# A change to a kernel

A Trainium2 kernel in Tile for eight cores. Each change is traced through the code before it is run; then its result is given, and at the end why.

## The inputs

From the reference program:

~~~python
kernel_name = 'mk_adaln_ffn_d1_seqx_r4_720240'
~~~

The reference program's inputs, by name, type and shape, before any split over the cores:

~~~text
x: bfloat16 [8, 256, 512]
cond_2048: bfloat16 [8, 512]
L0_cond_Wq: bfloat16 [256, 256]
L0_cond_Wk: bfloat16 [256, 256]
L0_cond_Wv: bfloat16 [256, 256]
L0_cond_b: bfloat16 [1]
L0_ffn_w1: bfloat16 [2048, 512]
L0_ffn_b1: bfloat16 [2048]
L0_ffn_ln_g: bfloat16 [2048]
L0_ffn_ln_b: bfloat16 [2048]
L0_ffn_w2: bfloat16 [512, 2048]
L0_ffn_b2: bfloat16 [512]
~~~

## The kernel

This version passes the check below.

~~~python
import contextlib
from concourse import bass, mybir
from concourse.kernels.custom_comms.mesh import tile_mesh_allgather_device
AF = mybir.ActivationFunctionType
ALU = mybir.AluOpType
AX = mybir.AxisListType
BF = mybir.dt.bfloat16
F32 = mybir.dt.float32
F16 = mybir.dt.float16
I16 = mybir.dt.int16
ENG = mybir.EngineType
NCORE = 8
RG = [list(range(NCORE))]
C = 256
T = 512
INNER = 2048
EPS = 1e-5
QFLOOR = 1e-5 * (1e-5 ** 0.5)
BOUND = 78.0
F16_MAGIC = 1536.0
NG = 4
R, J = 64, 2
W, D = INNER // J, T // J
def input_shard_spec():
    s = ("core_a", "core_b", "hbm")
    return {
        "x": (s, None, None),
        "cond_2048": (s, None),
        "L0_ffn_w1": (s, None),
        "L0_ffn_w2": (None, s),
    }
def kernel(tc, ins, outs):
    nc = tc.nc
    V, S, G, PE = nc.vector, nc.scalar, nc.gpsimd, nc.tensor
    out = outs[0]
    x, mask = ins["x"], ins["cond_2048"]
    with contextlib.ExitStack() as st:
        cp = st.enter_context(tc.sbuf_pool(name="const", bufs=1))
        wp = st.enter_context(tc.sbuf_pool(name="work", bufs=2))
        ps_s = st.enter_context(tc.psum_pool(name="ps_s", bufs=2))
        ps_av = st.enter_context(tc.psum_pool(name="ps_av", bufs=1))
        ps_m = st.enter_context(tc.psum_pool(name="ps_m", bufs=3))
        st.enter_context(tc.manual_schedule(engines={ENG.PE, ENG.Activation, ENG.DVE, ENG.Pool}))
        GUARDED = {ENG.PE, ENG.Activation, ENG.DVE, ENG.Pool, ENG.SP}
        cache = {}
        def tile(name, shape, dt):
            if name not in cache:
                cache[name] = cp.tile(shape, dt, name=name)
            return cache[name]
        def misc(shape, dt, name):
            return ps_m.tile(shape, dt, name=name, tag="misc")
        wq = {n: tile("w_" + n, [128, 2, C], BF) for n in ("Wq", "Wk", "Wv")}
        xs = tile("xs", [128, 2, T], BF)
        w1s = tile("w1s", [128, 2, T], BF)
        w2s = tile("w2s", [128, 4, 256], BF)
        mrow = tile("mrow", [4, 128], BF)
        def load_w(e, n, ob):
            e.dma_start(out=wq[n][:, ob], in_=ins["L0_cond_" + n][ob * 128:(ob + 1) * 128, :])
        load_w(nc.sync, "Wk", 0)
        load_w(nc.scalar, "Wq", 0)
        for a in range(2):
            (nc.sync, nc.scalar)[a].dma_start(out=xs[:, a], in_=x[0, a * 128:(a + 1) * 128, :])
        nc.sync.dma_start(out=w1s[:], in_=ins["L0_ffn_w1"].rearrange("(a p) t -> p a t", p=128))
        nc.sync.dma_start(out=wq["Wv"][:], in_=ins["L0_cond_Wv"].rearrange("(a p) c -> p a c", p=128))
        nc.sync.dma_start(out=mrow[:], in_=mask.rearrange("o (a p) -> (o a) p", p=128))
        load_w(nc.scalar, "Wq", 1)
        load_w(nc.scalar, "Wk", 1)
        nc.sync.dma_start(out=w2s[:], in_=ins["L0_ffn_w2"].rearrange("(a p) t -> p a t", p=128))
        ident = tile("ident", [128, 128], BF)
        identf = tile("identf", [128, 128], F32)
        ident16 = tile("ident16", [128, 128], F16)
        ones = tile("ones", [128, 128], F32)
        warm = tile("warm", [128, T], BF)
        nhalf = tile("nhalf", [128, 1], F32)
        onesb = tile("onesb", [128, 1], BF)
        nmagic = tile("nmagic", [128, 1], F32)
        magic = tile("magic", [128, 1], F32)
        bsum = tile("bsum", [128, 128], F32)
        swap = tile("swap", [128, 128], F32)
        wTq = tile("wTq", [128, 2, C], BF)
        wTk = tile("wTk", [128, 2, C], BF)
        hmask = tile("hmask", [128, 8], F32)
        wTv = tile("wTv", [128, 2, C], BF)
        vaug = tile("vaug", [128, 4, 16, 32], BF)
        V.memset(warm[:], 0.0)
        G.memset(ones[:], 1.0)
        G.affine_select(identf[:], ones[:], pattern=[[-1, 128]], compare_op=ALU.is_equal,
                        fill=0.0, base=0, channel_multiplier=1)
        V.tensor_copy(ident[:], identf[:])
        V.tensor_reduce(hmask[:], identf[:].rearrange("p (h d) -> p h d", d=16), AX.X, ALU.add)
        G.memset(vaug[:].rearrange("p a b c -> p (a b c)"), 0.0)
        G.memset(nhalf[:], -0.5)
        G.memset(onesb[:], 1.0)
        G.memset(nmagic[:], -F16_MAGIC)
        G.memset(magic[:], F16_MAGIC)
        G.tensor_copy(ident16[:], identf[:])
        bv = bsum[:].rearrange("p (j r) -> p j r", j=J)
        G.tensor_tensor(bv, identf[:, 0:R].unsqueeze(1).to_broadcast([128, J, R]),
                        identf[:, R:2 * R].unsqueeze(1).to_broadcast([128, J, R]), ALU.add)
        G.tensor_tensor(swap[:], bsum[:], identf[:], ALU.subtract)
        wps = ps_s.tile([128, 2, T], F32, name="sc", tag="sc")
        def warm_up(n):
            for i in range(n):
                PE.matmul(wps[:, 0], warm[:, :128], warm[:], start=True, stop=True)
        def w_transposed(n, ob, dst, evac):
            p = misc([128, 2, 128], BF, "wT_ps")
            for cb in range(2):
                PE.transpose(p[:, cb], wq[n][:, ob, cb * 128:(cb + 1) * 128], ident[:])
            evac(dst[:, :, ob * 128:(ob + 1) * 128], p[:])
        QT = tile("QT", [128, 2, T], BF)
        KT = tile("KT", [128, 2, T], BF)
        KZ = tile("KZ", [128, 16, T], BF)
        def proj(hg, w, dst):
            p = misc([128, T], F32, "pj_ps")
            for kc in range(2):
                PE.matmul(p[:], w[:, kc, hg * 128:(hg + 1) * 128], xs[:, kc], start=kc == 0, stop=kc == 1)
            return lambda evac: evac(dst[:, hg], p[:]), p[:]
        escale = [tile(f"escale{hg}", [128, 1], F32) for hg in range(2)]
        hscale = [tile(f"hscale{hg}", [128, 8], F32) for hg in range(2)]
        def bound(hg, k_ps=None, q_ps=None):
            mq, mk = tile(f"mq{hg}", [128, 1], F32), tile(f"mk{hg}", [128, 1], F32)
            V.tensor_reduce(mk[:], KT[:, hg] if k_ps is None else k_ps, AX.X, ALU.max, apply_absolute_value=True)
            V.tensor_reduce(mq[:], QT[:, hg] if q_ps is None else q_ps, AX.X, ALU.max, apply_absolute_value=True)
            V.tensor_tensor(mq[:], mq[:], mk[:], ALU.mult)
        def bound_scale(hg):
            p = misc([128, 8], F32, "bd_ps")
            PE.matmul(p[:], cache[f"mq{hg}"][:].to_broadcast([128, 128]), hmask[:], start=True, stop=True)
            V.tensor_reduce(cache[f"mk{hg}"][:], p[:], AX.X, ALU.max)
            V.tensor_scalar(escale[hg][:], cache[f"mk{hg}"][:], 4.0 * BOUND, 0.25, ALU.is_le, ALU.mult)
            V.tensor_scalar(hscale[hg][:], hmask[:], escale[hg][:], 4.0, ALU.mult, ALU.mult)
        def k_heads(E, *hs):
            for h in hs:
                E.tensor_scalar(KZ[:, h], KT[:, h // 8], hscale[h // 8][:, h % 8:h % 8 + 1], None, ALU.mult)
        mcol = tile("mcol", [128, 4], F32)
        def mask_column():
            p = misc([128, 4], BF, "mcol_ps")
            PE.transpose(p[:], mrow[:], ident[:4, :4])
            V.tensor_copy(mcol[:], p[:])
            V.tensor_copy(vaug[:, :, :, 16:17], mcol[:].unsqueeze(2).unsqueeze(3).to_broadcast([128, 4, 16, 1]))
        msum = tile("msum", [128, 2], F32)
        def all_masked():
            p = misc([128, 4], F32, "ms_ps")
            PE.matmul(p[:], ones[:], mcol[:], start=True, stop=True)
            V.tensor_reduce(msum[:, 0:1], p[:], AX.X, ALU.add)
            V.tensor_scalar(msum[:, 1:2], msum[:, 0:1], 0.0, None, ALU.is_le)
            V.tensor_scalar(msum[:, 0:1], msum[:, 0:1], 0.0, None, ALU.is_gt)
            V.tensor_scalar(vaug[:, 3, :, 16:17], vaug[:, 3, :, 16:17], msum[:, 1:2], None, ALU.add)
        def vproj(tt):
            p = misc([128, C], F32, "v_ps")
            for kc in range(2):
                PE.matmul(p[:], xs[:, kc, tt * 128:(tt + 1) * 128], wTv[:, kc], start=kc == 0, stop=kc == 1)
            V.tensor_scalar(vaug[:, tt, :, 0:16], p[:].rearrange("p (h d) -> p h d", d=16),
                            mcol[:, tt:tt + 1], None, ALU.mult)
        W1T = tile("W1T", [128, 8, 4, 256], BF)
        W2T = tile("W2T", [128, 8, 2, T], BF)
        asum = [tile(f"asum{i}", [128, 1], F32) for i in range(2)]
        asums = [tile(f"asums{i}", [128, 8, 1], F32) for i in range(2)]
        wmean = [tile(f"wmean{i}", [128, 1], F32) for i in range(2)]
        wm127 = [tile(f"wm127{i}", [128, 1], F32) for i in range(2)]
        thr = [tile(f"thr{i}", [128, 1], F32) for i in range(2)]
        nthr = [tile(f"nthr{i}", [128, 1], F32) for i in range(2)]
        oall = [tile(f"oall{g}", [128, 8, D], BF) for g in range(NG)]
        shared = [a[:] for a in asums] + [W1T[:], W2T[:]] + [o[:] for o in oall]
        exchange = contextlib.ExitStack()
        ccs = []
        def open_exchange():
            ccs.append(exchange.enter_context(tc.collective(replica_groups=RG, shared_outs=shared, sems=len(shared))))
        def share(i, dst, src):
            ccs[0].remote_dma_broadcast_einops(dst, src, remote_sem=ccs[0].sems[i], repeat="R p f -> S p R f")
        def arrived(i):
            ccs[0].wait_inc(ccs[0].sems[i], 16, acquire=[shared[i]])
        def weight_sum(i, w, E):
            wf = w[:].rearrange("p a b -> p (a b)")
            if E is V:
                V.tensor_reduce(asum[i][:], wf, AX.X, ALU.add, apply_absolute_value=True)
            else:
                S.activation(tile("tern1", [128, 1024], BF)[:], wf, AF.Abs, accum_out=asum[i][:])
            share(i, asums[i][:], asum[i][:])
        def weight_means(i):
            p = misc([128, 8], F32, "as_ps")
            PE.matmul(p[:], ones[:], asums[i][:, :, 0], start=True, stop=True)
            m = wmean[i]
            V.tensor_reduce(m[:], p[:], AX.X, ALU.add)
            V.tensor_scalar(m[:], m[:], 1.0 / (INNER * T), 1e-5, ALU.mult, ALU.max)
            V.tensor_scalar(thr[i][:], m[:], 0.5, None, ALU.mult)
            V.tensor_scalar(nthr[i][:], m[:], -0.5, None, ALU.mult)
            V.tensor_scalar(wm127[i][:], m[:], 1.0 / 127.0, None, ALU.mult)
        def ternary(i, w):
            pos = wp.tile([128, 1024], BF, name="pos")
            neg = wp.tile([128, 1024], BF, name="neg")
            tern = tile(f"tern{i}", [128, 1024], BF)
            wf = w[:].rearrange("p a b -> p (a b)")
            V.tensor_scalar(pos[:], wf, thr[i][:], None, ALU.is_gt)
            V.tensor_scalar(neg[:], wf, nthr[i][:], None, ALU.is_lt)
            V.tensor_tensor(tern[:], pos[:], neg[:], ALU.subtract)
        def ternary_T(i, nb):
            p = misc([128, 1024], BF, "tern_ps")
            tv = cache[f"tern{i}"][:].rearrange("p (a b) -> p a b", a=nb)
            nk = 1024 // nb // 128
            pv = p[:].rearrange("p (k b) -> p k b", k=nk)
            for a in range(nb):
                for k in range(nk):
                    PE.transpose(pv[:, k, a * 128:(a + 1) * 128], tv[:, a, k * 128:(k + 1) * 128], ident[:])
            V.tensor_copy(tile(f"mine{i}", [128, 1024], BF)[:], p[:])
        def weights_send(i):
            share(2 + i, (W1T, W2T)[i][:].rearrange("p r k c -> p r (k c)"), cache[f"mine{i}"][:])
        def late(out_ap, in_ap):
            nc.sync.dma_start(out=out_ap, in_=in_ap)
        b1 = tile("b1", [128, INNER], BF)
        lng = tile("lng", [128, W], BF)
        lnb = tile("lnb", [128, W], BF)
        xr = tile("xr", [128, NG, D], BF)
        br = tile("br", [128, D], BF)
        xb = tile("xb", [128, NG, D], F32)
        def late_loads():
            late(b1[:], ins["L0_ffn_b1"][:].unsqueeze(0).to_broadcast([128, INNER]))
            for t, n in ((lng, "L0_ffn_ln_g"), (lnb, "L0_ffn_ln_b")):
                for j in range(J):
                    late(t[j * R:(j + 1) * R, :], ins[n][j * W:(j + 1) * W].unsqueeze(0).to_broadcast([R, W]))
            for j in range(J):
                sl, dl = slice(j * R, (j + 1) * R), slice(j * D, (j + 1) * D)
                late(xr[sl], x[0].rearrange("(g r) t -> r g t", r=R)[:, :, dl])
                late(br[sl], ins["L0_ffn_b2"][dl].unsqueeze(0).to_broadcast([R, D]))
            late(mbc[:], mask[0:1, :].to_broadcast([128, T]))
            late(bcol[:], ins["L0_cond_b"][:].unsqueeze(0).to_broadcast([128, 1]))
        mbc = tile("mbc", [128, T], BF)
        bcol = tile("bcol", [128, 1], BF)
        def residual():
            G.tensor_tensor(xb[:], xr[:], br[:].unsqueeze(1).to_broadcast([128, NG, D]), ALU.add)
        steps = [(sg, kt, hp) for sg in range(4) for kt in range(4) for hp in range(2)]
        scs, avs, pts = {}, {}, {}
        def scores(n):
            if n >= len(steps):
                return
            sg, kt, hp = steps[n]
            scs[n] = ps_s.tile([128, 2, T], F32, name="sc", tag="sc")
            for hh in range(2):
                h = sg * 4 + hp + 2 * hh
                if n == 0:
                    PE.matmul(scs[n][:, hh], KT[h * 16:h * 16 + 16, 0, :128], QT[h * 16:h * 16 + 16, 0, :],
                              start=True, stop=True)
                else:
                    PE.matmul(scs[n][:, hh], KZ[:, h, kt * 128:(kt + 1) * 128], QT[:, h // 8, :],
                              start=True, stop=True)
        def exp(n):
            pts[n] = wp.tile([128, 2, T], BF, name="pt", bufs=4)
            S.activation(pts[n][:], scs.pop(n)[:], AF.Exp, scale=escale[0][:] if n == 0 else 0.25)
        def values(n):
            sg, kt, hp = steps[n]
            if (kt, hp) == (0, 0):
                avs[sg] = ps_av.tile([128, 4, 4, 32], F32, name="av", tag="av")
            pt = pts.pop(n)
            for hh in range(2):
                h = hp + 2 * hh
                for qt in range(4):
                    PE.matmul(avs[sg][:, qt, h, :], pt[:, hh, qt * 128:(qt + 1) * 128], vaug[:, kt, sg * 4 + h, :],
                              start=(kt == 0 and h == 0 and qt == 0), stop=kt == 3, skip_group_check=True)
        def col(g, name):
            return tile(f"{name}{g}", [128, 1], F32)[:]
        recs = tile("recs", [128, NG, 4, 4, 1], F32)
        def normalize(g):
            p = avs[g]
            yT = tile(f"yT{g}", [128, 4, R], BF)
            rec = recs[:, g]
            V.reciprocal(rec, p[:, :, :, 16:17])
            V.tensor_tensor(yT[:].rearrange("p q (h d) -> p q h d", d=16), p[:, :, :, 0:16],
                            rec.to_broadcast([128, 4, 4, 16]), ALU.mult)
        def quant(qs, amax):
            V.tensor_scalar(qs, amax, QFLOOR, 1.0 / 127.0, ALU.max, ALU.mult)
            V.reciprocal(qs, qs)
        ycs = {}
        def rows(g):
            yc = misc([128, T], BF, "yc_ps")
            for qt in range(4):
                for j in range(J):
                    PE.transpose(yc[j * R:(j + 1) * R, qt * 128:(qt + 1) * 128], cache[f"yT{g}"][:, qt], ident[:])
            V.tensor_reduce(col(g, "am"), yc[:], AX.X, ALU.max, apply_absolute_value=True)
            quant(col(g, "qs"), col(g, "am"))
            ycs[g] = yc
        def squares(g):
            yT = cache[f"yT{g}"]
            G.tensor_tensor(tile(f"ysq{g}", [128, 4, R], BF)[:], yT[:], yT[:], ALU.mult)
        qbs = {}
        def row_sums(g):
            p = qbs[g] = misc([128, R + 1], F32, "qb_ps")
            for qt in range(4):
                for j in range(J):
                    PE.matmul(p[j * R:(j + 1) * R, R:], cache[f"ysq{g}"][:, qt], onesb[:], start=qt == 0, stop=qt == 3)
        def quantize(g):
            row_sums(g)
            qb = qbs[g]
            PE.matmul(qb[:, :R], col(g, "qs")[:R].to_broadcast([R, 128]), identf[:R, :R], start=True, stop=True)
            yi = wp.tile([128, 4, R], I16, name="yi")
            V.tensor_tensor(yi[:], cache[f"yT{g}"][:], qb[:, :R].unsqueeze(1).to_broadcast([128, 4, R]), ALU.mult)
            V.tensor_scalar(col(g, "dq"), qb[:, R:], 1.0 / T, EPS, ALU.mult, ALU.add)
            G.tensor_tensor(col(g, "dq"), col(g, "dq"), nhalf[:], ALU.pow)
            V.tensor_copy(tile(f"xq{g}", [128, 4, R], BF)[:], yi[:])
        def dequant(dq, amax, k, E=V):
            E.tensor_scalar(dq, dq, amax, 1e-5, ALU.mult, ALU.max)
            E.tensor_scalar(dq, dq, wm127[k][:], None, ALU.mult)
        def scale1(g):
            dequant(col(g, "dq"), col(g, "am"), 0)
            V.reciprocal(col(g, "rdq"), col(g, "dq"))
            V.tensor_scalar(tile(f"dg{g}", [128, R], BF)[:], ident[:, :R], col(g, "rdq"), None, ALU.mult)
            V.tensor_scalar(col(g, "hd"), col(g, "dq"), 0.5, None, ALU.mult)
        f1ps = {}
        def ffn1(g, c, ks, wide=False):
            if (g, c) not in f1ps:
                if wide:
                    f1ps[g, c] = ps_s.tile([128, 512], F32, name="f1_ps", tag="sc")[:]
                else:
                    f1ps[g, c] = misc([128, 512], F32, "f1_ps")[:]
            p = f1ps[g, c]
            for k in ks:
                for j in range(J):
                    c0 = j * W + c * 512
                    if k < 4:
                        lhsT, rhs = cache[f"xq{g}"][:, k], W1T[:, c0 // 256:c0 // 256 + 2, k, :]
                    else:
                        lhsT, rhs = cache[f"dg{g}"][:], b1[:, c0:c0 + 512]
                    PE.matmul(p[j * R:(j + 1) * R], lhsT, rhs, start=k == 0, stop=k == 4)
        ths = {}
        def tanh(g, c):
            p = f1ps[g, c]
            th = wp.tile([128, 512], BF, name="th", bufs=3)
            S.activation(th[:], p, AF.Tanh, scale=col(g, "hd"))
            ths[g, c] = th
        def umul(g, c):
            V.scalar_tensor_tensor(tile(f"u{g}{c}", [128, 512], BF)[:], ths[g, c][:], 1.0, f1ps[g, c],
                                   ALU.add, ALU.mult)
        def gelu_table():
            S.activation(tile("gt", [128, 1], F32)[:], nhalf[:], AF.Gelu)
        def sums(g, c):
            return tile(f"sm{g}{c}", [128, 2], F32)[:]
        def gpart(g, c):
            return tile(f"g{g}{c}", [128, 512], BF)[:]
        def gelu(g, *cs):
            for c in cs or (0, 1):
                S.activation(gpart(g, c), cache[f"u{g}{c}"][:], AF.Gelu, scale=col(g, "hd"),
                             accum_out=sums(g, c)[:, 0:1])
        def gelu_sq(g, *cs):
            for c in cs or (0, 1):
                S.activation(tile(f"jb{g}", [128, W], BF)[:, :512], gpart(g, c), AF.Square,
                             accum_out=sums(g, c)[:, 1:2])
        def row_stats(g):
            for c in range(2):
                V.scalar_tensor_tensor(tile(f"jb{g}", [128, W], BF)[:, :512], gpart(g, c), 1.0, gpart(g, c),
                                       ALU.mult, ALU.mult, accum_out=sums(g, c)[:, 1:2])
        def ln_stats(g):
            p = misc([128, 2], F32, "xs_ps")
            for c in range(2):
                PE.matmul(p[:], bsum[:], sums(g, c), start=c == 0, stop=c == 1)
            nmu, e2, var = col(g, "nmu"), col(g, "e2"), col(g, "var")
            V.tensor_scalar(nmu, p[:, 0:1], -1.0 / INNER, None, ALU.mult)
            V.tensor_scalar(e2, p[:, 1:2], 1.0 / INNER, EPS, ALU.mult, ALU.add)
            V.scalar_tensor_tensor(var, nmu, nmu, e2, ALU.mult, ALU.subtract, reverse1=True)
            G.tensor_tensor(var, var, nhalf[:], ALU.pow)
        def ln_norm(g):
            hn = tile(f"hn{g}", [128, W], BF)
            for c in range(2):
                V.tensor_scalar(hn[:, c * 512:(c + 1) * 512], gpart(g, c), col(g, "nmu"), col(g, "var"),
                                ALU.add, ALU.mult)
        def ln_gain(g, E):
            E.tensor_tensor(cache[f"hn{g}"][:], cache[f"hn{g}"][:], lng[:], ALU.mult)
        def ln_bias(g, E):
            E.tensor_tensor(cache[f"hn{g}"][:], cache[f"hn{g}"][:], lnb[:], ALU.add)
        def absmax(g):
            V.tensor_reduce(col(g, "a2"), cache[f"hn{g}"][:], AX.X, ALU.max, apply_absolute_value=True)
        def amax(g):
            p = misc([128, 1], F32, "am_ps")
            PE.matmul(p[:], swap[:], col(g, "a2"), start=True, stop=True)
            V.tensor_scalar(col(g, "am2"), p[:], col(g, "a2"), None, ALU.max)
            quant(col(g, "q2"), col(g, "am2"))
        def hn_sq(g):
            S.activation(tile(f"jb{g}", [128, W], BF)[:], cache[f"hn{g}"][:], AF.Square, accum_out=col(g, "s2"))
        def scale2_pool(g):
            p = misc([128, 1], F32, "xs_ps")
            PE.matmul(p[:], bsum[:], col(g, "s2"), start=True, stop=True)
            V.tensor_scalar(col(g, "d2"), p[:], 1.0 / INNER, EPS, ALU.mult, ALU.add)
            G.tensor_tensor(col(g, "d2"), col(g, "d2"), nhalf[:], ALU.pow)
        def scale2(g, E=G):
            dequant(col(g, "d2"), col(g, "am2"), 1, E)
        NB = W // 128
        HB = NB // 2
        def hq(g, E=None):
            for c in range(2):
                dst, src = tile(f"hq{g}{c}", [128, 512], F16)[:], cache[f"hn{g}"][:, c * 512:(c + 1) * 512]
                if E is S:
                    S.activation(dst, src, AF.Identity, scale=col(g, "q2"), bias=magic[:])
                else:
                    V.tensor_scalar(dst, src, col(g, "q2"), F16_MAGIC, ALU.mult, ALU.add)
        def busy(n, p=None):
            if p is None:
                p = misc([128, 512], F32, "busy_ps")[:]
            for i in range(n):
                PE.matmul(p, ident[:], xs[:, 0], start=True, stop=True)
        def hT(g, c, E, wide=False):
            if wide:
                p = ps_s.tile([128, HB, 128], F16, name="hT_ps", tag="sc")
            else:
                p = misc([128, HB, 128], F16, "hT_ps")
            for b in range(HB):
                PE.transpose(p[:, b], cache[f"hq{g}{c}"][:, b * 128:(b + 1) * 128], ident16[:])
            t = tile(f"hT{g}{c}", [128, HB, 128], BF)
            if E is V:
                V.tensor_scalar(t[:], p[:], -F16_MAGIC, None, ALU.add)
            else:
                S.activation(t[:], p[:], AF.Identity, bias=nmagic[:])
        f2ps = {}
        def ffn2(g, pool="sc", cs=(0, 1)):
            if g not in f2ps:
                if pool == "sc":
                    f2ps[g] = ps_s.tile([128, T], F32, name="f2_ps", tag="sc")
                else:
                    f2ps[g] = ps_av.tile([128, T], F32, name="f2_ps", tag="av")
            p = f2ps[g][:, :D]
            for c in cs:
                for b in range(HB):
                    for j in range(J):
                        it = j * NB + c * HB + b
                        for jj in range(J):
                            PE.matmul(p[jj * R:(jj + 1) * R], cache[f"hT{g}{c}"][:, b, j * R:(j + 1) * R],
                                      W2T[:, it // 2, it % 2, jj * D:(jj + 1) * D],
                                      start=(c, b, j) == (0, 0, 0), stop=(c, b, j) == (1, HB - 1, J - 1))
        def output(g):
            V.scalar_tensor_tensor(tile(f"o{g}", [128, D], BF)[:], f2ps[g][:, :D], col(g, "d2"), xb[:, g],
                                   ALU.mult, ALU.add)
        def output_slow(g):
            t = tile(f"ot{g}", [128, D], F32)
            S.activation(t[:], f2ps[g][:, :D], AF.Copy, scale=col(g, "d2"))
            G.tensor_tensor(tile(f"o{g}", [128, D], BF)[:], t[:], xb[:, g], ALU.add)
        def send(g):
            share(4 + g, oall[g][:], cache[f"o{g}"][:])
        def store(g):
            arrived(4 + g)
            for j in range(J):
                (nc.sync, nc.scalar if g >= 2 else nc.sync)[j].dma_start(
                    out=out[:, g * R:(g + 1) * R, j * D:(j + 1) * D].rearrange("b r d -> r b d"),
                    in_=oall[g][j * R:(j + 1) * R])
        flag = tile("flag", [1, 1], mybir.dt.int32)
        inside = tile("inside", [128, NG * 16], F32)
        below = tile("below", [128, NG * 16], F32)
        def guard_check():
            r = recs[:].rearrange("p g a b o -> p (g a b o)")
            G.tensor_scalar(inside[:], r, 1e-30, None, ALU.is_ge)
            G.tensor_scalar(below[:], r, 1e30, None, ALU.is_le)
            G.tensor_tensor(inside[:], inside[:], below[:], ALU.mult)
        def guard_flag():
            p = misc([1, NG * 16], F32, "in_ps")
            PE.matmul(p[:], ones[:, 0:1], inside[:], start=True, stop=True)
            cnt = tile("cnt", [1, 1], F32)
            V.tensor_reduce(cnt[:], p[:], AX.X, ALU.add)
            V.tensor_scalar(cnt[:], cnt[:], escale[0][0:1], escale[1][0:1], ALU.mult, ALU.mult)
            V.tensor_scalar(cnt[:], cnt[:], msum[0:1, 0:1], None, ALU.mult)
            V.tensor_scalar(flag[:], cnt[:], float(128 * NG), None, ALU.is_lt)
        def safe_attention():
            vun = tile("vun", [128, 4, C], BF)
            nb = tile("nb", [128, T], F32)
            bf = tile("bf", [128, 1], F32)
            V.tensor_copy(bf[:], bcol[:])
            V.tensor_scalar(nb[:], mbc[:], 1e30, -1e30, ALU.mult, ALU.add)
            for tt in range(4):
                p = misc([128, C], F32, "v_ps")
                for kc in range(2):
                    PE.matmul(p[:], xs[:, kc, tt * 128:(tt + 1) * 128], wTv[:, kc], start=kc == 0, stop=kc == 1)
                V.tensor_copy(vun[:, tt], p[:])
            for h in range(16):
                yT = cache[f"yT{h // 4}"]
                kz = wp.tile([128, T], BF, name="kz", bufs=1)
                V.tensor_scalar(kz[:], KT[:, h // 8], hmask[:, h % 8:h % 8 + 1], None, ALU.mult)
                for qt in range(4):
                    p = misc([128, T], F32, "ss_ps")
                    PE.matmul(p[:], QT[:, h // 8, qt * 128:(qt + 1) * 128], kz[:], start=True, stop=True)
                    s = wp.tile([128, T], F32, name="ss")
                    nm = wp.tile([128, 1], F32, name="nm")
                    sm = wp.tile([128, 1], F32, name="ssum")
                    e = wp.tile([128, T], BF, name="se")
                    eT = wp.tile([128, 4, 128], BF, name="seT")
                    V.tensor_scalar(s[:], p[:], 0.25, bf[:], ALU.mult, ALU.add)
                    V.tensor_tensor(s[:], s[:], mbc[:], ALU.mult)
                    V.tensor_tensor(s[:], s[:], nb[:], ALU.add)
                    V.tensor_reduce(nm[:], s[:], AX.X, ALU.max)
                    V.tensor_scalar(nm[:], nm[:], -1.0, None, ALU.mult)
                    S.activation(e[:], s[:], AF.Exp, bias=nm[:], accum_out=sm[:])
                    pT = misc([128, 4, 128], BF, "sT_ps")
                    for kt in range(4):
                        PE.transpose(pT[:, kt], e[:, kt * 128:(kt + 1) * 128], ident[:])
                    V.tensor_copy(eT[:], pT[:])
                    pv = misc([128, 16], F32, "sv_ps")
                    for kt in range(4):
                        PE.matmul(pv[:], eT[:, kt], vun[:, kt, h * 16:(h + 1) * 16], start=kt == 0, stop=kt == 3)
                    V.reciprocal(sm[:], sm[:])
                    V.tensor_scalar(yT[:, qt, h % 4 * 16:h % 4 * 16 + 16], pv[:], sm[:], None, ALU.mult)
        rvs = []
        def guard_load():
            rvs.append(nc.values_load(flag[:], engines=GUARDED, min_val=0, max_val=1))
        def guarded(rest):
            with tc.If(rvs[0] < 1, preferred_fallthrough_block=True) as usual:
                rest()
            with usual.Else():
                safe_attention()
                f1ps.clear()
                for f, a in list(pieces):
                    f(*a)
                rest()
        open_exchange()
        warm_up(4)
        w_transposed("Wk", 0, wTk, V.tensor_copy)
        w_transposed("Wq", 0, wTq, S.copy)
        warm_up(2)
        ek, k_ps = proj(0, wTk, KT)
        eq, q_ps = proj(0, wTq, QT)
        weight_sum(0, w1s, S)
        bound(0, k_ps, q_ps)
        ek(S.copy)
        eq(S.copy)
        busy(2)
        bound_scale(0)
        scores(0)
        busy(3)
        k_heads(V, 1, 3)
        k_heads(V, 0, 2)
        for ob in range(2):
            w_transposed("Wv", ob, wTv, V.tensor_copy)
        k_heads(G, 4)
        arrived(0)
        k_heads(G, 6, 5, 7)
        scores(1)
        def project(hg, w, dst):
            proj(hg, w, dst)[0](V.tensor_copy)
        pieces = []
        def run(f, *a):
            pieces.append((f, a))
            f(*a)
        L = lambda f, *a: (lambda: f(*a))
        P = lambda f, *a: (lambda: run(f, *a))
        def F(g, c, *ks):
            return P(ffn1, g, c, ks)
        plan = {
            0: [mask_column, L(vproj, 0), L(vproj, 1)],
            1: [L(w_transposed, "Wq", 1, wTq, V.tensor_copy)],
            2: [L(weight_means, 0), L(ternary, 0, w1s)],
            3: [L(w_transposed, "Wk", 1, wTk, V.tensor_copy), L(vproj, 2)],
            4: [L(project, 1, wTq, QT)],
            5: [L(ternary_T, 0, 2), L(weights_send, 0)],
            6: [L(vproj, 3), all_masked],
            7: [L(project, 1, wTk, KT)],
            8: [P(squares, 0), L(bound, 1)],
            10: [P(rows, 0), L(bound_scale, 1)],
            11: [L(k_heads, V, 8, 10), L(k_heads, G, 12, 14)],
            12: [P(quantize, 0), L(k_heads, V, 9, 11), L(weight_sum, 1, w2s, V), L(arrived, 2)],
            13: [P(scale1, 0)],
            14: [F(0, 0, 0, 1), residual],
            15: [F(0, 0, 2)],
            16: [],
            17: [P(squares, 1), F(0, 0, 3, 4), L(arrived, 1)],
            18: [P(rows, 1), L(weight_means, 1)],
            19: [P(tanh, 0, 0), P(umul, 0, 0), F(0, 1, 0, 1), L(ternary, 1, w2s)],
            20: [P(quantize, 1), F(0, 1, 2)],
            21: [P(scale1, 1), F(0, 1, 3, 4), L(k_heads, V, 13, 15)],
            22: [L(ternary_T, 1, 4), L(weights_send, 1)],
            23: [P(tanh, 0, 1), P(umul, 0, 1)],
            25: [P(squares, 2), P(rows, 2)],
            26: [],
            27: [P(gelu, 0), F(1, 0, 0, 1, 2, 3, 4), P(quantize, 2), F(1, 1, 0, 1, 2, 3, 4),
                 P(tanh, 1, 0), P(umul, 1, 0), F(2, 0, 0, 1, 2, 3), P(scale1, 2), P(tanh, 1, 1), P(umul, 1, 1),
                 F(2, 0, 4), P(gelu, 1), F(2, 1, 0, 1, 2, 3, 4), P(row_stats, 0), P(ln_stats, 0), L(scores, 29), L(values, 26), P(busy, 3),
                 P(gelu_sq, 1, 0), P(tanh, 2, 0), P(gelu_sq, 1, 1), P(tanh, 2, 1), P(umul, 2, 0),
                 P(ln_norm, 0), P(ln_gain, 0, V), P(ln_stats, 1), P(busy, 3), P(ln_bias, 0, V), P(umul, 2, 1)],
            28: [P(ln_norm, 1), P(ln_gain, 1, V), L(arrived, 3), P(busy, 1)],
            29: [P(ln_bias, 1, G), P(absmax, 0), P(busy, 1)],
        }
        late_loads()
        for n in range(32):
            exp(n)
            if n != 27:
                scores(n + 2)
            if n and n != 27:
                values(n - 1)
            if n % 8 == 0 and n:
                normalize(n // 8 - 1)
            for piece in plan.get(n, ()):
                piece()
        values(31)
        def busy1(n):
            if (3, 0) not in f1ps:
                f1ps[3, 0] = ps_s.tile([128, 512], F32, name="f1_ps", tag="sc")[:]
            busy(n, f1ps[3, 0])
        def busy2(n):
            if 0 not in f2ps:
                f2ps[0] = ps_av.tile([128, T], F32, name="f2_ps", tag="av")
            busy(n, f2ps[0][:])
        def busy3(n, g=1):
            f2ps[g] = ps_s.tile([128, T], F32, name="f2_ps", tag="sc")
            busy(n, f2ps[g][:])
        normalize(3)
        run(gelu_table)
        run(squares, 3)
        guard_check()
        run(busy1, 3)
        run(amax, 0)
        run(rows, 3)
        run(hq, 0)
        run(busy1, 3)
        run(gelu, 2)
        run(gelu_sq, 2, 0)
        run(quantize, 3)
        run(hT, 0, 0, S)
        run(hT, 0, 1, S)
        run(scale1, 3)
        guard_flag()
        run(hn_sq, 0)
        run(ffn1, 3, 0, (0, 1, 2, 3, 4), True)
        run(absmax, 1)
        run(ffn1, 3, 1, (0, 1, 2, 3, 4), True)
        run(tanh, 3, 0)
        run(umul, 3, 0)
        guard_load()
        run(gelu_sq, 2, 1)
        run(tanh, 3, 1)
        run(gelu, 3, 0)
        run(gelu_sq, 3, 0)
        run(umul, 3, 1)
        run(amax, 1)
        run(ln_stats, 2)
        run(gelu, 3, 1)
        run(gelu_sq, 3, 1)
        run(ln_norm, 2)
        run(hq, 1, S)
        run(ffn2, 0, "av")
        run(scale2_pool, 0)
        run(scale2, 0)
        run(ln_stats, 3)
        run(ln_gain, 2, V)
        run(ln_bias, 2, V)
        run(hT, 1, 0, S)
        run(hT, 1, 1, S)
        def rest():
            f2ps.pop(1, None)
            f2ps.pop(2, None)
            f2ps.pop(3, None)
            busy3(4)
            output_slow(0)
            send(0)
            run(hn_sq, 1)
            absmax(2)
            ln_norm(3)
            amax(2)
            hq(2, S)
            ln_gain(3, V)
            ln_bias(3, V)
            ffn2(1)
            hT(2, 0, S)
            hT(2, 1, S)
            absmax(3)
            scale2_pool(1)
            scale2(1)
            busy3(1, 2)
            amax(3)
            hn_sq(2)
            output_slow(1)
            send(1)
            hq(3)
            hn_sq(3)
            ffn2(2, "sc", (0,))
            hT(3, 0, V)
            hT(3, 1, V)
            scale2_pool(2)
            ffn2(2, "sc", (1,))
            scale2(2, V)
            busy3(1, 3)
            output(2)
            scale2_pool(3)
            send(2)
            scale2(3, V)
            store(0)
            ffn2(3)
            store(1)
            output(3)
            send(3)
            store(2)
            store(3)
        guarded(rest)
        exchange.close()
~~~

## The check

Each version is built for the chip and then run in the instruction-level simulator with its race detector on. The run must end, and the outputs must be finite and agree with the reference within bounds. A version can fail by a data race, a semaphore race, a deadlock, NaN or inf, wrong values, a read of memory that it has not written, or a refusal by the build. The simulator fills memory that was never written with NaN and refuses most reads of bytes that still belong to an earlier tile. Tile gives a tile its slot at its first write; tiles of one tag take their slots in the order in which the code first writes them, while other ready work may be reordered; a deadlock over slots is found when the kernel is built.

## Change 1, to the kernel above

~~~diff
--- before.py
+++ after.py
@@ -396,7 +396,7 @@
                 PE.matmul(p, ident[:], xs[:, 0], start=True, stop=True)
         def hT(g, c, E, wide=False):
             if wide:
-                p = ps_s.tile([128, HB, 128], F16, name="hT_ps", tag="sc")
+                p = ps_av.tile([128, HB, 128], F16, name="hT_ps", tag="av")
             else:
                 p = misc([128, HB, 128], F16, "hT_ps")
             for b in range(HB):
@@ -650,7 +650,7 @@
             ln_gain(3, V)
             ln_bias(3, V)
             ffn2(1)
-            hT(2, 0, S)
+            hT(2, 0, S, True)
             hT(2, 1, S)
             absmax(3)
             scale2_pool(1)
@@ -663,12 +663,11 @@
             hq(3)
             hn_sq(3)
             ffn2(2, "sc", (0,))
-            hT(3, 0, V)
+            hT(3, 0, V, True)
             hT(3, 1, V)
             scale2_pool(2)
             ffn2(2, "sc", (1,))
             scale2(2, V)
-            busy3(1, 3)
             output(2)
             scale2_pool(3)
             send(2)
~~~

### Trace

1. The diff, in order.
 - Hunk 1: in `hT`, the `wide` branch takes its tile from `ps_av`, tag "av", `bufs=1`, in place of `ps_s`, tag "sc", `bufs=2`. Shape stays `[128, HB, 128]` F16.
 - Hunk 2: `hT(2, 0, S)` becomes `hT(2, 0, S, True)`, moving from "misc" to "av".
 - Hunk 3: `hT(3, 0, V)` becomes `hT(3, 0, V, True)`, likewise. `busy3(1, 3)` goes, which first created `f2ps[3]` in "sc" with one dummy matmul.

2. Shape and operands. W = 1024, NB = 8, HB = 4, so the tile holds 4 x 128 x 2 = 1024 bytes per partition, inside one 2 KiB bank. The transposes are F16 in and F16 out, each a unit-step run of 128 starting on a 4-byte boundary. By the Trainium skill's PSUM page such a transpose puts each element at its own address. ScalarE (g = 2) and VectorE (g = 3) read the result, and both may read PSUM. No refusal arises here, and the space is already reserved: "av" holds `[128, 4, 4, 32]` F32, which is 2048 bytes.

3. Removed `busy3(1, 3)`: does anything lose its tile? `ffn2(3)` has `if g not in f2ps`, and the start of `rest` does `f2ps.pop(3, None)`, so `ffn2(3)` creates the "sc" tile itself. Its first matmul per region carries `start=(c, b, j) == (0, 0, 0)`. The "sc" order in `rest` is f2ps[1], f2ps[2], f2ps[3] on two slots. The third needs f2ps[1], last read by `output_slow(1)`, which stands before `ffn2(3)`. No increment or wait was written by hand in the removed line. This hunk is harmless.

4. "av" holders before `rest`. `values` creates avs[0] to avs[3] in turn, each last read by `normalize(g)`. After `normalize(3)`, `run(ffn2, 0, "av")` creates f2ps[0] in the single slot. `busy2` is defined but never called. So on entering `guarded(rest)`, the slot belongs to f2ps[0].

5. First call of `rest`, in the `If`. `output_slow(0)` reads `f2ps[0][:, :D]` on ScalarE. Later `hT(2, 0, S, True)` makes a new "av" tile whose first write is a PE transpose. With one slot, that write must wait until f2ps[0] is released. Is `output_slow(0)` the last access of f2ps[0]? In this branch, yes; no other line there names f2ps[0].

6. Second branch. `Else` runs `safe_attention()`, `f1ps.clear()`, then every entry of `pieces`. `run` appended `(ffn2, (0, "av"))`, so it is replayed. In it, `if g not in f2ps` is tested for g = 0. Which lines remove key 0? `rest` pops only 1, 2 and 3, and `f1ps.clear()` concerns another dictionary. Key 0 is therefore still present, and the replay writes the same tile object. The second `rest()` then reads it again in `output_slow(0)`.

7. So f2ps[0] has these accessors in code order: the matmuls before the guard, `output_slow(0)` in the `If`, the matmuls in the `Else`, and `output_slow(0)` in the `Else`. A tile's release depends on all its accessors, so it comes after the last one. The new hT_ps of the `If` branch is first written before that, and "av" has no second slot. PE, Activation, DVE and Pool are under `manual_schedule`, and each `If` block is scheduled as one unit, so the `Else` accesses cannot be pulled ahead of the transposes. The transpose needs the slot; the slot needs accesses traced after the transpose. That is a cycle over slots.

8. Before the change, did anything in `rest` take "av"? The calls there were `ffn2(1)`, `ffn2(2, "sc", ...)`, `ffn2(3)` and `busy3`, all "sc", and `amax`, `scale2_pool` and `hT` without `wide`, all "misc". f2ps[0] could keep its slot through both branches. The pops of 1, 2, 3 are what gives the "sc" tiles fresh objects in the second trace; key 0 has no such line.

9. Second new use: hT(3, 0) follows hT(2, 0) in "av". The earlier tile is read by its own `S.activation` within `hT`, and each call makes a fresh object, so this pair alone would close.

10. Forecast. The one fault is the slot cycle of steps 6 and 7, certain on every schedule and met at build, before any run. If the builder instead handed the slot over early, the replay would touch a tile that lost its bytes, a less likely form. A deadlock found while building is expected.

Verdict before the run: it deadlocks (chance of passing: 6 in 100).

### Result

The version deadlocked.

~~~text
concourse.bass_interp.DeadlockException: Deadlock detected!
Tile hT_ps_1395 (needed by I-1396, InstMatmult from kernel.py::403) is waiting for a slot of tag 'av' of pool 'ps_av' (bufs=1); all of that tag's slots are held by f2_ps_1266.
If the tiles on a line above must be live at the same time, raise bufs= for their tag or give some of them another tag.
Core 0, ins I-1397, InstMatmult from kernel.py::403 deadlocked waiting for instruction I-1396, InstMatmult from kernel.py::403 to start in instruction I-1397
Core 0, ins I-1398, InstMatmult from kernel.py::403 deadlocked waiting for instruction I-1396, InstMatmult from kernel.py::403 to start in instruction I-1398
Core 0, ins I-1401, InstActivation from kernel.py::408 deadlocked waiting for instruction I-1398, InstMatmult from kernel.py::403 to complete in instruction I-1401
Core 0, ins I-1401, InstActivation from kernel.py::408 deadlocked waiting for instruction I-1397, InstMatmult from kernel.py::403 to complete in instruction I-1401
Core 0, ins I-1401, InstActivation from kernel.py::408 deadlocked waiting for instruction I-1396, InstMatmult 
~~~

## Trying a fix

Steps 6 and 7 found it: `hT_ps_1395` waits for the single 'av' slot, held by `f2_ps_1266`, which is f2ps[0]. A repair must end that tile before the guard and give the replay a fresh one; hence `output_slow(0)` becomes a piece and `f2ps` is cleared.

~~~diff
--- before.py
+++ after.py
@@ -501,4 +501,5 @@
                 safe_attention()
                 f1ps.clear()
+                f2ps.clear()
                 for f, a in list(pieces):
                     f(*a)
@@ -636,4 +637,5 @@
         run(hT, 1, 0, S)
         run(hT, 1, 1, S)
+        run(output_slow, 0)
         def rest():
             f2ps.pop(1, None)
@@ -641,5 +643,4 @@
             f2ps.pop(3, None)
             busy3(4)
-            output_slow(0)
             send(0)
             run(hn_sq, 1)
~~~

The first f2ps[0] now has its last read before the guard, so both wide `hT` calls can take "av" in turn. The replay makes a fresh f2ps[0], read by the replayed `output_slow(0)` before the second `rest`. Values stay the same: `d2`, `xb` and `o0` are ready or rewritten in order, and no space is added. The remaining risk is a slot passed between the two arms, which "sc" and "misc" tiles already do. Chance of passing: 87 in 100.

The patched version passed the check.

It was not run on a chip. It cures the cycle and keeps both wide `hT` calls. "A repair must end that tile before the guard" is too strong: `hT` tiles left in "misc", as in the kernel before the change, need neither edit. Clearing `f2ps` without moving `output_slow(0)` was not tried. Given up is that call's place inside `rest`, after `busy3(4)`.

## Why change 1 failed

The rule, from the code and the build's message: with `bufs=1` a new "av" tile gets the slot only after every access of its holder, counted over both arms. Before the change nothing in `rest` took "av", so `f2ps[0]` could keep the slot through the `If` and the `Else`, and a replay that reused its object did no harm.

On a chip. The build stops while the instructions are being ordered, so no program exists and nothing reaches a chip.

The trace in hindsight. Steps 6 and 7 decided it and hold. One sentence of step 8 is false: `busy3` assigns `f2ps[g] = ps_s.tile(...)` on every call, so before the change it gave keys 1, 2 and 3 fresh tiles without the pops. Only with `busy3(1, 3)` gone does key 3 depend on its pop. The cause does not rest on this. The patched version also lacks `busy3(1, 3)`, which bears out step 3 for that line: its removal is harmless in the simulator. Step 3's "This hunk is harmless" is too wide for the failing version, since that hunk also holds `hT(3, 0, V, True)`, which by the rule above would wait for the same slot. The patched version keeps both wide calls and passes, as step 9 expected of the pair. The closing alternative in step 10, a slot handed over early, was a guess about the builder; the first result rules it out.

To carry over. When a new tile is put, inside one arm of a conditional, on a tag with no free slot, find every access, before the conditional and over all arms, of the tile whose slot it needs: a tile written before the conditional and used inside it keeps its slot until the conditional ends, and a replayed list of calls that keeps the same tile object in a dictionary can place an access in the later arm.
